# Expert phase: per-tile copies of the second bias, with the weight-copy counts and weight-prefetch waits reworked

A Trainium2 kernel in raw Bass, reviewed for correctness before it was run.

## The reference

~~~python
import numpy as np
import jax
import jax.numpy as jnp
def _softmax(x, axis=-1):
    return jax.nn.softmax(x, axis=axis)
def _gelu(x):
    return jax.nn.gelu(x, approximate=True)
def _silu(x):
    return jax.nn.silu(x)
def _sigmoid(x):
    return jax.nn.sigmoid(x)
def _layernorm(x, axis=-1, eps=1e-05):
    m = jnp.mean(x, axis=axis, keepdims=True)
    v = jnp.var(x, axis=axis, keepdims=True)
    return (x - m) / jnp.sqrt(v + eps)
def _scatter_add(tgt, idx, src, axis=0):
    return tgt.at[idx].add(src)
def _segment_sum(src, seg, n):
    return jax.ops.segment_sum(src, seg, n)
kernel_name = 'mk_gnn_resnorm_d2_gnn_r8_46cb7a'
def setup_inputs(seed: int=0):
    np.random.seed(seed)
    _w = jnp.asarray
    def _rec_inputs():
        import jax
        import jax.numpy as jnp
        _gk = jax.random.key(seed)
        x = -0.0003713 + 1 * jax.random.normal(jax.random.fold_in(_gk, 1), (6250, 256), jnp.float32)
        _s = jax.random.randint(jax.random.fold_in(_gk, 2), (50000,), 0, 6250, jnp.int32)
        _d = jax.random.randint(jax.random.fold_in(_gk, 3), (50000,), 0, 6250, jnp.int32)
        _loop = jnp.arange(6250, dtype=jnp.int32)
        src = jnp.concatenate([_s, _d, _loop])
        dst = jnp.concatenate([_d, _s, _loop])
        _o = jnp.argsort(dst, stable=True)
        src = src[_o]
        dst = dst[_o]
        return (x, src, dst)
    x, src, dst = _rec_inputs()
    def _L0_gnn_setup():
        import jax, jax.numpy as jnp
        import numpy as np
        N, M, E = (6250, 1250, 62500)
        IN_CH, OUT_CH, HEADS = (256, 32, 8)
        NEG_SLOPE = 0.2
        EPS = 1e-16
        key = jax.random.key(seed)
        k1, k2, k3, k4, k5, k6 = jax.random.split(key, 6)
        x = jax.random.normal(k1, (N, IN_CH), dtype=jnp.float32)
        node_idx = jax.random.randint(k2, (E,), 0, N, dtype=jnp.int32)
        edge_idx = jax.random.randint(k3, (E,), 0, M, dtype=jnp.int32)
        hyperedge_index = jnp.stack([node_idx, edge_idx], axis=0)
        hyperedge_attr = jax.random.normal(k4, (M, IN_CH), dtype=jnp.float32)
        W = jax.random.normal(k5, (IN_CH, HEADS * OUT_CH), dtype=jnp.float32) / np.sqrt(IN_CH)
        att = jax.random.normal(k6, (1, HEADS, 2 * OUT_CH), dtype=jnp.float32) / np.sqrt(2 * OUT_CH)
        return {'x': x, 'hyperedge_index': hyperedge_index, 'hyperedge_attr': hyperedge_attr, 'W': W, 'att': att}
    _L0_gnn_all = _L0_gnn_setup()
    _L0_gnn_in = {k: v for k, v in _L0_gnn_all.items() if k in ('hyperedge_attr', 'W', 'att')}
    del _L0_gnn_all
    def _L1_gnn_setup():
        import jax, jax.numpy as jnp
        import numpy as np
        N_NODES = 2048
        N_EDGES = 32768
        D_IN = 256
        D = 256
        H = 512
        E = 64
        TOP_K = 2
        CAP = 1024
        BN_EPS = 1e-05
        def _moe_ff(x, Wg, bg, w1, b1, w2, b2):
            N = x.shape[0]
            logits = x @ Wg + bg
            vals, idx = jax.lax.top_k(logits, TOP_K)
            gates = jax.nn.softmax(vals, axis=-1)
            e_flat = idx.reshape(-1)
            g_flat = gates.reshape(-1)
            tok = jnp.arange(N * TOP_K) // TOP_K
            order = jnp.argsort(e_flat)
            e_s, tok_s, g_s = (e_flat[order], tok[order], g_flat[order])
            counts = jnp.bincount(e_flat, length=E)
            offs = jnp.concatenate([jnp.zeros((1,), counts.dtype), jnp.cumsum(counts)[:-1]])
            rank = jnp.arange(N * TOP_K) - offs[e_s]
            valid = rank < CAP
            slot = jnp.where(valid, e_s * CAP + rank, E * CAP)
            buf = jnp.zeros((E * CAP + 1, D), x.dtype).at[slot].set(x[tok_s])
            h = buf[:E * CAP].reshape(E, CAP, D)
            h1 = jax.nn.gelu(jnp.einsum('ecd,edh->ech', h, w1) + b1[:, None, :], approximate=False)
            h2 = jnp.einsum('ech,ehd->ecd', h1, w2) + b2[:, None, :]
            out_buf = h2.reshape(E * CAP, D)
            y_s = jnp.where(valid[:, None], out_buf[jnp.minimum(slot, E * CAP - 1)], 0.0)
            return jnp.zeros((N, D), x.dtype).at[tok_s].add(g_s[:, None] * y_s)
        def _forward(feats, W_gc, b_gc, W_res, b_res, Wg, bg, w1, b1, w2, b2, gamma, beta, src, dst):
            n = feats.shape[0]
            ones = jnp.ones((src.shape[0],), feats.dtype)
            deg_out = jnp.clip(jax.ops.segment_sum(ones, src, num_segments=n), 1.0)
            deg_in = jnp.clip(jax.ops.segment_sum(ones, dst, num_segments=n), 1.0)
            h = feats * jax.lax.rsqrt(deg_out)[:, None]
            m = jax.ops.segment_sum(h[src], dst, num_segments=n) * jax.lax.rsqrt(deg_in)[:, None]
            gc = m @ W_gc + b_gc
            x = gc + (feats @ W_res + b_res)
            core = _moe_ff(x, Wg, bg, w1, b1, w2, b2)
            y = x + core
            mean = jnp.mean(y, axis=0)
            var = jnp.mean((y - mean) ** 2, axis=0)
            return (y - mean) * jax.lax.rsqrt(var + BN_EPS) * gamma + beta
        key = jax.random.key(seed)
        ks = jax.random.split(key, 16)
        s = lambda d: 1.0 / np.sqrt(d)
        inp = {'feats': jax.random.normal(ks[0], (N_NODES, D_IN), jnp.float32), 'W_gc': jax.random.normal(ks[1], (D_IN, D), jnp.float32) * s(D_IN), 'b_gc': jnp.zeros((D,), jnp.float32), 'W_res': jax.random.normal(ks[2], (D_IN, D), jnp.float32) * s(D_IN), 'b_res': jnp.zeros((D,), jnp.float32), 'Wg': jax.random.normal(ks[3], (D, E), jnp.float32) * s(D), 'bg': jnp.zeros((E,), jnp.float32), 'w1': jax.random.normal(ks[4], (E, D, H), jnp.float32) * s(D), 'b1': jnp.zeros((E, H), jnp.float32), 'w2': jax.random.normal(ks[5], (E, H, D), jnp.float32) * s(H), 'b2': jnp.zeros((E, D), jnp.float32), 'gamma': jnp.ones((D,), jnp.float32), 'beta': jnp.zeros((D,), jnp.float32), 'src': jax.random.randint(ks[6], (N_EDGES,), 0, N_NODES), 'dst': jax.random.randint(ks[7], (N_EDGES,), 0, N_NODES)}
        return inp
    _L1_gnn_all = _L1_gnn_setup()
    _L1_gnn_in = {k: v for k, v in _L1_gnn_all.items() if k in ('W_gc', 'b_gc', 'W_res', 'b_res', 'Wg', 'bg', 'w1', 'b1', 'w2', 'b2', 'gamma', 'beta')}
    del _L1_gnn_all
    return {'x': x, 'src': src, 'dst': dst, 'L0_gnn_hyperedge_attr': _L0_gnn_in['hyperedge_attr'], 'L0_gnn_W': _L0_gnn_in['W'], 'L0_gnn_att': _L0_gnn_in['att'], 'L1_gnn_W_gc': _L1_gnn_in['W_gc'], 'L1_gnn_b_gc': _L1_gnn_in['b_gc'], 'L1_gnn_W_res': _L1_gnn_in['W_res'], 'L1_gnn_b_res': _L1_gnn_in['b_res'], 'L1_gnn_Wg': _L1_gnn_in['Wg'], 'L1_gnn_bg': _L1_gnn_in['bg'], 'L1_gnn_w1': _L1_gnn_in['w1'], 'L1_gnn_b1': _L1_gnn_in['b1'], 'L1_gnn_w2': _L1_gnn_in['w2'], 'L1_gnn_b2': _L1_gnn_in['b2'], 'L1_gnn_gamma': _L1_gnn_in['gamma'], 'L1_gnn_beta': _L1_gnn_in['beta']}
def reference(x, src, dst, L0_gnn_hyperedge_attr, L0_gnn_W, L0_gnn_att, L1_gnn_W_gc, L1_gnn_b_gc, L1_gnn_W_res, L1_gnn_b_res, L1_gnn_Wg, L1_gnn_bg, L1_gnn_w1, L1_gnn_b1, L1_gnn_w2, L1_gnn_b2, L1_gnn_gamma, L1_gnn_beta):
    import jax
    import jax.numpy as jnp
    def _L0_gnn_ref(x, hyperedge_index, hyperedge_attr, W, att):
        import jax, jax.numpy as jnp
        import numpy as np
        N, M, E = (6250, 1250, 62500)
        IN_CH, OUT_CH, HEADS = (256, 32, 8)
        NEG_SLOPE = 0.2
        EPS = 1e-16
        node = hyperedge_index[0]
        edge = hyperedge_index[1]
        num_nodes = x.shape[0]
        num_edges = hyperedge_attr.shape[0]
        xh = (x @ W).reshape(num_nodes, HEADS, OUT_CH)
        eh = (hyperedge_attr @ W).reshape(num_edges, HEADS, OUT_CH)
        x_i = xh[node]
        x_j = eh[edge]
        alpha = jnp.sum(jnp.concatenate([x_i, x_j], axis=-1) * att, axis=-1)
        alpha = jax.nn.leaky_relu(alpha, NEG_SLOPE)
        amax = jax.ops.segment_max(alpha, node, num_segments=num_nodes)
        alpha = jnp.exp(alpha - amax[node])
        asum = jax.ops.segment_sum(alpha, node, num_segments=num_nodes)
        alpha = alpha / (asum[node] + EPS)
        ones = jnp.ones((node.shape[0],), dtype=x.dtype)
        D = jax.ops.segment_sum(ones, node, num_segments=num_nodes)
        Dinv = jnp.where(D > 0, 1.0 / D, 0.0)
        B = jax.ops.segment_sum(ones, edge, num_segments=num_edges)
        Binv = jnp.where(B > 0, 1.0 / B, 0.0)
        msg1 = Binv[edge][:, None, None] * alpha[:, :, None] * x_i
        out_e = jax.ops.segment_sum(msg1, edge, num_segments=num_edges)
        msg2 = Dinv[node][:, None, None] * alpha[:, :, None] * out_e[edge]
        out_n = jax.ops.segment_sum(msg2, node, num_segments=num_nodes)
        return out_n.reshape(num_nodes, HEADS * OUT_CH)
    def _L1_gnn_ref(feats, W_gc, b_gc, W_res, b_res, Wg, bg, w1, b1, w2, b2, gamma, beta, src, dst):
        import jax, jax.numpy as jnp
        import numpy as np
        N_NODES = 2048
        N_EDGES = 32768
        D_IN = 256
        D = 256
        H = 512
        E = 64
        TOP_K = 2
        CAP = 1024
        BN_EPS = 1e-05
        def _moe_ff(x, Wg, bg, w1, b1, w2, b2):
            N = x.shape[0]
            logits = x @ Wg + bg
            vals, idx = jax.lax.top_k(logits, TOP_K)
            gates = jax.nn.softmax(vals, axis=-1)
            e_flat = idx.reshape(-1)
            g_flat = gates.reshape(-1)
            tok = jnp.arange(N * TOP_K) // TOP_K
            order = jnp.argsort(e_flat)
            e_s, tok_s, g_s = (e_flat[order], tok[order], g_flat[order])
            counts = jnp.bincount(e_flat, length=E)
            offs = jnp.concatenate([jnp.zeros((1,), counts.dtype), jnp.cumsum(counts)[:-1]])
            rank = jnp.arange(N * TOP_K) - offs[e_s]
            valid = rank < CAP
            slot = jnp.where(valid, e_s * CAP + rank, E * CAP)
            buf = jnp.zeros((E * CAP + 1, D), x.dtype).at[slot].set(x[tok_s])
            h = buf[:E * CAP].reshape(E, CAP, D)
            h1 = jax.nn.gelu(jnp.einsum('ecd,edh->ech', h, w1) + b1[:, None, :], approximate=False)
            h2 = jnp.einsum('ech,ehd->ecd', h1, w2) + b2[:, None, :]
            out_buf = h2.reshape(E * CAP, D)
            y_s = jnp.where(valid[:, None], out_buf[jnp.minimum(slot, E * CAP - 1)], 0.0)
            return jnp.zeros((N, D), x.dtype).at[tok_s].add(g_s[:, None] * y_s)
        def _forward(feats, W_gc, b_gc, W_res, b_res, Wg, bg, w1, b1, w2, b2, gamma, beta, src, dst):
            n = feats.shape[0]
            ones = jnp.ones((src.shape[0],), feats.dtype)
            deg_out = jnp.clip(jax.ops.segment_sum(ones, src, num_segments=n), 1.0)
            deg_in = jnp.clip(jax.ops.segment_sum(ones, dst, num_segments=n), 1.0)
            h = feats * jax.lax.rsqrt(deg_out)[:, None]
            m = jax.ops.segment_sum(h[src], dst, num_segments=n) * jax.lax.rsqrt(deg_in)[:, None]
            gc = m @ W_gc + b_gc
            x = gc + (feats @ W_res + b_res)
            core = _moe_ff(x, Wg, bg, w1, b1, w2, b2)
            y = x + core
            mean = jnp.mean(y, axis=0)
            var = jnp.mean((y - mean) ** 2, axis=0)
            return (y - mean) * jax.lax.rsqrt(var + BN_EPS) * gamma + beta
        return _forward(feats, W_gc, b_gc, W_res, b_res, Wg, bg, w1, b1, w2, b2, gamma, beta, src, dst)
    edge_index = jnp.stack([src, dst])
    x = _layernorm(x + _L0_gnn_ref(x, edge_index, L0_gnn_hyperedge_attr, L0_gnn_W, L0_gnn_att), axis=-1)
    x = _layernorm(x + _L1_gnn_ref(x, L1_gnn_W_gc, L1_gnn_b_gc, L1_gnn_W_res, L1_gnn_b_res, L1_gnn_Wg, L1_gnn_bg, L1_gnn_w1, L1_gnn_b1, L1_gnn_w2, L1_gnn_b2, L1_gnn_gamma, L1_gnn_beta, src, dst), axis=-1)
    return x
_drawn_inputs = setup_inputs
def setup_inputs(seed=0):
    import zlib
    import numpy as np
    out = dict(_drawn_inputs(seed))
    spreads = {'L1_gnn_b_gc': (0.0, 0.1),
     'L1_gnn_b_res': (0.0, 0.1),
     'L1_gnn_bg': (0.0, 0.1),
     'L1_gnn_b1': (0.0, 0.1),
     'L1_gnn_b2': (0.0, 0.1),
     'L1_gnn_gamma': (1.0, 0.2),
     'L1_gnn_beta': (0.0, 0.1)}
    factors = {'L0_gnn_hyperedge_attr': 8.0, 'L0_gnn_W': 5.096, 'L0_gnn_att': 8.0}
    for name, (base, spread) in spreads.items():
        noise = np.random.default_rng([zlib.crc32(name.encode()), seed]).standard_normal(out[name].shape)
        drawn = base * np.exp(spread * noise) if base else spread * noise
        out[name] = jnp.asarray(drawn.astype(out[name].dtype))
    for name, factor in factors.items():
        out[name] = (out[name] * factor).astype(out[name].dtype)
    return out
~~~

## The kernel before

This version passed the check below.

Parts that the change does not touch are left out, as marked.

~~~python
from contextlib import ExitStack
import concourse.bass as bass
from concourse import mybir
F32 = mybir.dt.float32
F16 = mybir.dt.float16
BF16 = mybir.dt.bfloat16
I32 = mybir.dt.int32
I16 = mybir.dt.int16
ALU = mybir.AluOpType
ACT = mybir.ActivationFunctionType
X = mybir.AxisListType.X
P = 128
NODES, FEAT = 6250, 256
NTILE = -(-NODES // P)
LAST = NODES - (NTILE - 1) * P
EDGES = 106250
STEP = 17
EFULL = EDGES // P
EREST = EDGES - P * EFULL
ECOLS = EFULL + 1
ECOL = -(-ECOLS // 2) * 2
PAIR = 2 * P
NT = -(-2 * (EDGES // PAIR + NTILE) // 16) * 16
NTM = 4 * P
NTT = -(-(EDGES // P + NTILE) // 16) * 16
NTTM = 7 * P
HEADS, CH = 8, 32
HYPER = 1250
HC = HYPER + 1
HCH = 10
SKIP = float(1 << 20)
BANK = 512
EPS_LN = 1e-5
EXPERTS, HID, CAP = 64, 512, 1024
MT = (2 * NODES) // P + EXPERTS
SLOTS = EXPERTS * CAP
ZCOLS = 2048
assert SLOTS * FEAT % (P * ZCOLS) == 0 and NT // 2 <= NTM
MIDDLE = float(29 * 2048)
EQA = NTILE * FEAT * 2 // ECOL
# ... lines 41 to 65 left out
PER = 7
HALVES = 5
EARLY = PER * NTILE
# ... lines 69 to 91 left out
def phase_rank(nc, k):
    with ExitStack() as ctx:
        sb = lambda n, s, d: ctx.enter_context(nc.sbuf_tensor(n, s, d))
        ps = lambda n, s, d: ctx.enter_context(nc.psum_tensor(n, s, d))
        sem = k.sem
        HIGH = 64
        ROWS = HIGH + NTILE
# ... lines 99 to 121 left out
        T = ps("column_totals", [P, 2 * BANK], F32)
        V = ps("slots_by_bucket", [P, 2, 2 * BANK], F32)
# ... lines 124 to 145 left out
        def _(sp):
# ... lines 147 to 151 left out
            for j in range(2):
                sp.dma_start(k.tab[j, :].rearrange("(p t) -> p t", p=P), tabi[0][:, j, :]).then_inc(s_out, 16)
            sp.dma_start(k.tabD[0, :].rearrange("(p t) -> p t", p=P), tabi[1][:, :]).then_inc(s_out, 16)
            sp.wait_ge(s_out, stored)
# ... lines 156 to 281 left out
def phase_project(nc, k):
    with ExitStack() as ctx:
        sb = lambda n, s, d: ctx.enter_context(nc.sbuf_tensor(n, s, d))
        ps = lambda n, s, d: ctx.enter_context(nc.psum_tensor(n, s, d))
        sem = k.sem
        RING = 16
        ROUNDS = ECOL // RING
        HEAD = ECOL - (NTILE // 2) * 2 * RING
        HNT = NT // 2
        W = sb("W", [P, 2, FEAT], F32)
# ... lines 292 to 458 left out
def phase_count(nc, k):
    with ExitStack() as ctx:
        sb = lambda n, s, d: ctx.enter_context(nc.sbuf_tensor(n, s, d))
        sem = k.sem
        Q, U = 4, 5
        edges = k.edgesS
        tab = sb("tabrow", [1, NTM], I32)
        ohn = sb("onehot_node", [P, U, Q, P], BF16)
        ohe = sb("onehot_edge", [P, U, Q, HC], BF16)
# ... lines 468 to 472 left out
        run = ctx.enter_context(nc.psum_tensor("running", [P, 3 * BANK], F32))
# ... lines 474 to 489 left out
        BLOCKS = NT // Q
# ... lines 491 to 493 left out
        def _(sp):
            sp.dma_start(tab[:, :], k.tab[0:1, :]).then_inc(s_in, 16)
            sp.wait_ge(s_z, 7)
            sp.dma_start(k.DS.rearrange("(p t) c -> p t c", p=P), fill[:, :, :]).then_inc(s_fill, 16)
            sp.wait_ge(s_in, loaded)
            with sp.Fori(0, NT // Q) as i:
                for q in range(Q // 2):
                    bucket = sp.value_load(tab[0:1, bass.ds(i * (Q // 2) + q, 1)], min_val=0, max_val=NTILE)
                    sp.wait_ge(s_evac, bucket + 1)
                    sp.sem_inc(s_go, 1)
# ... lines 504 to 573 left out
        def _(act):
# ... lines 575 to 578 left out
            def snapshot(b, u, used):
                ends = act.value_load(k.ends[0:1, bass.ds(b, 1)], min_val=1, max_val=NT)
                act.wait_ge(s_mm, ends + 1)
                if used is not None:
# ... lines 583 to 622 left out
def phase_softmax(nc, k):
    with ExitStack() as ctx:
        sb = lambda n, s, d: ctx.enter_context(nc.sbuf_tensor(n, s, d))
        ps = lambda n, s, d: ctx.enter_context(nc.psum_tensor(n, s, d))
        sem = k.sem
        HALF = HEADS // 2
        CEIL = 1e28
# ... lines 630 to 643 left out
        OE = ps("OE", [P, 2, 3 * BANK], F32)
# ... lines 645 to 833 left out
def phase_messages_back(nc, k):
    with ExitStack() as ctx:
        sb = lambda n, s, d: ctx.enter_context(nc.sbuf_tensor(n, s, d))
        ps = lambda n, s, d: ctx.enter_context(nc.psum_tensor(n, s, d))
        sem = k.sem
        Q, B = 4, 4
        NI = NT // Q
        ROW = FEAT + HEADS
# ... lines 842 to 844 left out
        edges = k.edgesS
        tab = sb("tabrowS", [1, NTM], I32)
        idx = sb("idxS", [P, NT], I32)
        oh = sb("ohS", [P, B, Q, P], F32)
# ... lines 849 to 882 left out
        def _(sp):
            sp.dma_start(Rl[:, :], k.total[:, 0:HYPER]).then_inc(s_in, 16)
            sp.dma_start(tab[:, :], k.tab[1:2, :]).then_inc(s_in, 16)
            sp.wait_ge(s_oe, HCH // 2 + 1)
            sp.dma_start(k.OEB.rearrange("(c p) n -> p c n", p=P), oeb[:, :, :]).then_inc(s_tb, 16)
# ... lines 888 to 959 left out
        def _(act):
# ... lines 961 to 967 left out
            def buckets(n, u):
                at = [act.value_load(tab[0:1, bass.ds(n * (Q // 2) + q, 1)], min_val=0, max_val=NTILE - 1) for q in range(Q // 2)]
                act.wait_ge(s_U, n + 1)
                act.sem_inc(idle["act"], 1)
# ... lines 972 to 1001 left out
        def _(dve):
# ... lines 1003 to 1042 left out
            def buckets(n):
                return [dve.value_load(tab[0:1, bass.ds(n * (Q // 2) + g, 1)], min_val=0, max_val=NTILE - 1) for g in range(Q // 2)]
            def add(n, u, at):
                for g in range(Q // 2):
# ... lines 1047 to 1082 left out
def phase_first_norm(nc, k):
    with ExitStack() as ctx:
        sb = lambda n, s, d: ctx.enter_context(nc.sbuf_tensor(n, s, d))
        ps = lambda n, s, d: ctx.enter_context(nc.psum_tensor(n, s, d))
        sem = k.sem
        K = 7
        NR = NTILE // K
        Wc = sb("W_gc_in", [P, 2, FEAT], F32)
        XB = 4
# ... lines 1092 to 1231 left out
def phase_gather(nc, k):
    with ExitStack() as ctx:
        sb = lambda n, s, d: ctx.enter_context(nc.sbuf_tensor(n, s, d))
        ps = lambda n, s, d: ctx.enter_context(nc.psum_tensor(n, s, d))
        sem = k.sem
        Q, B = 4, 4
        edges, tab, idx = k.edgesT, k.tabT, k.idxT
        oh = sb("ohT", [P, B, Q, P], F32)
        rows = sb("rows", [P, B, Q, FEAT + 1], F32)
# ... lines 1241 to 1266 left out
        NI = NTT // Q
# ... lines 1268 to 1348 left out
        def _(dve):
# ... lines 1350 to 1355 left out
            def add(n, u, more):
                to = [dve.value_load(tab[0:1, bass.ds(n * Q + q, 1)], min_val=0, max_val=NTILE - 1) for q in range(Q)]
                for q in range(Q):
                    m = k.big2[:, bass.ds(to[q], 1), :].rearrange("p a n -> p (a n)")
# ... lines 1360 to 1372 left out
def phase_route(nc, k):
    with ExitStack() as ctx:
        sb = lambda n, s, d: ctx.enter_context(nc.sbuf_tensor(n, s, d))
        ps = lambda n, s, d: ctx.enter_context(nc.psum_tensor(n, s, d))
        sem = k.sem
        G, E = 7, EXPERTS
        NR = NTILE // G
# ... lines 1380 to 1384 left out
        L = sb("L", [P, G, E], F32)
        M = sb("M", [P, G, E], F32)
        pos = sb("pos", [P, G, E], F32)
        A = [sb("A0", [P, NTILE, E], F32), sb("A1", [P, NTILE, E], F32)]
        T = sb("T", [P, 2, G, E], F32)
# ... lines 1390 to 1407 left out
        t2i = sb("t2i", [P, 2, 2], I32)
        b1r = sb("b1r", [EXPERTS, HID], F32)
        p3 = ps("p3", [P, 2, BANK], F32)
        pL = ps("pL", [P, 2, BANK], F32)
# ... lines 1412 to 1506 left out
                        if t + 1 < NTILE and (t + 1) % G:
                            turn(t + 1)
                        logits(t)
                    if r + 1 < NR:
                        turn((r + 1) * G)
                if r:
                    ranks(r - 1)
            pe.matmul(pS[:, 0:E], k.ones[:, :], cum[:, (NR - 1) % 2, G, :], start=True, stop=True).then_inc(s_tot, 1)
            pe.wait_ge(s_b, 16)
            pe.wait_ge(s_x3T, NTILE)
            for c in range(HID // P):
                last = pe.transpose(p3[:, 0, c * E:(c + 1) * E], b1r[:, c * P:(c + 1) * P], k.ident[0:E, 0:E])
            last.then_inc(s_bt, 1)
        @block.scalar
        def _(act):
            act.wait_ge(s_sq, 1)
            act.activation(din[:, :], din[:, :], ACT.Sqrt).then_inc(s_sq, 1)
            for t in range(NTILE):
                act.wait_ge(s_tr3, t + 1)
                if t >= 2:
                    act.wait_ge(s_lg, t - 1)
                act.activation(x3T[:, t % 2, :, :].rearrange("p c n -> p (c n)"), p3[:, t % 2, 0:2 * P], ACT.Copy).then_inc(s_x3T, 1)
            act.wait_ge(s_dv, 1)
            act.activation(k.gate[:, 1, :], v[:, 1, :], ACT.Exp).then_inc(s_ex, 1)
        @block.vector
        def _(dve):
            o = k.order.on(dve)
            wide = lambda t: t.unsqueeze(2).to_broadcast([P, G, E])
            along = lambda t: t.unsqueeze(1).to_broadcast([P, G, E])
            flat = lambda m: m.rearrange("p i e -> p (i e)")
            num = along(k.iota[:, 0:E])
            o(dve.tensor_scalar(din[:, :], k.big2[:, :, FEAT], 1.0, None, ALU.max))
            dve.sem_inc(s_sq, 1)
            dve.memset(zero[:, :], 0.0).then_inc(s_z, 1)
            o(dve.memset(cum[:, 0, 0, :], 0.0))
            dve.wait_ge(s_cst, 3)
            o(dve.tensor_scalar(padskip[:, :], rowmask[:, :], -SKIP, SKIP, ALU.mult, ALU.add))
            dve.wait_ge(s_sq, 2)
            o(dve.reciprocal(din[:, :], din[:, :]))
            dve.wait_ge(s_w, loaded)
            def mix(r):
                dve.wait_ge(s_rr[r % 2], 16 * (r // 2 + 1))
                for t in range(r * G, (r + 1) * G):
                    x = k.big2[:, t, 0:FEAT]
                    dve.scalar_tensor_tensor(x, x, din[:, t:t + 1], rr[:, r % 2, t - r * G, :], ALU.mult, ALU.add).then_inc(s_x3, 1)
            def choose(r):
                u = r % 2
                dve.wait_ge(s_lg, (r + 1) * G)
                o(dve.tensor_tensor(L[:, :, :], pL[:, u, 0:G * E].rearrange("p (i e) -> p i e", e=E), along(bg[:, :]), ALU.add))
                dve.sem_inc(s_L, 1)
                for j in range(2):
                    top = v[:, j, r * G:(r + 1) * G]
                    o(dve.tensor_reduce(top, L[:, :, :], X, ALU.max))
                    o(dve.tensor_tensor(M[:, :, :], L[:, :, :], wide(top), ALU.is_lt))
                    o(dve.scalar_tensor_tensor(M[:, :, :], M[:, :, :], 1024.0, num, ALU.mult, ALU.add))
                    o(dve.tensor_reduce(first[:, :], M[:, :, :], X, ALU.min))
                    o(dve.tensor_tensor(A[j][:, r * G:(r + 1) * G, :], num, wide(first[:, :]), ALU.is_equal))
                    if j == 0:
                        o(dve.scalar_tensor_tensor(L[:, :, :], A[0][:, r * G:(r + 1) * G, :], -1e30, L[:, :, :], ALU.mult, ALU.add))
                    if r == NR - 1:
                        o(dve.tensor_scalar(A[j][:, NTILE - 1, :], A[j][:, NTILE - 1, :], rowmask[:, :], None, ALU.mult))
                o(dve.tensor_tensor(T[:, u, :, :], A[0][:, r * G:(r + 1) * G, :], A[1][:, r * G:(r + 1) * G, :], ALU.add))
                if r:
                    o(dve.tensor_copy(cum[:, u, 0, :], cum[:, 1 - u, G, :]))
                for i in range(G):
                    o(dve.tensor_tensor(cum[:, u, i + 1, :], cum[:, u, i, :], T[:, u, i, :], ALU.add))
                dve.sem_inc(s_A, 1)
            def place(r):
                u = r % 2
                rank = pR[:, u, 0:G * E].rearrange("p (i e) -> p i e", e=E)
                dve.wait_ge(s_pr, r + 1)
                o(dve.tensor_scalar(M[:, :, :], rank, float(CAP), SKIP, ALU.is_ge, ALU.mult))
                o(dve.tensor_tensor(pos[:, :, :], rank, along(ebase[:, :]), ALU.add))
                dve.sem_inc(s_prf, 1)
                o(dve.tensor_tensor(pos[:, :, :], pos[:, :, :], M[:, :, :], ALU.add))
                for j in range(2):
                    o(dve.tensor_tensor(M[:, :, :], A[j][:, r * G:(r + 1) * G, :], pos[:, :, :], ALU.mult))
                    o(dve.tensor_reduce(slot[:, r * G:(r + 1) * G, j], M[:, :, :], X, ALU.add))
                if r == NR - 1:
                    o(dve.tensor_scalar(slot[:, NTILE - 1, :], slot[:, NTILE - 1, :], padskip[:, :], None, ALU.add))
                dve.tensor_copy(sidx[:, r * G:(r + 1) * G, :], slot[:, r * G:(r + 1) * G, :]).then_inc(s_idx, 1)
            mix(0)
            for r in range(NR):
                if r + 1 < NR:
                    mix(r + 1)
                choose(r)
                if r:
                    place(r - 1)
            o(dve.tensor_tensor(v[:, 1, :], v[:, 1, :], v[:, 0, :], ALU.subtract))
            dve.sem_inc(s_dv, 1)
            place(NR - 1)
            dve.wait_ge(s_tot, 1)
            o(dve.tensor_scalar(e3[:, 0, :], pS[:, 0:E], float(CAP), float(P - 1), ALU.min, ALU.add))
            o(dve.tensor_copy(e3i[:, :], e3[:, 0, :]))
            o(dve.tensor_scalar(e3i[:, :], e3i[:, :], 7, None, ALU.arith_shift_right))
            o(dve.tensor_copy(e3[:, 0, :], e3i[:, :]))
            o(dve.tensor_tensor_scan(e3[:, 1, :], k.ones[:, 0:E], e3[:, 0, :], 0.0, ALU.mult, ALU.add))
            o(dve.tensor_tensor(cmp2[:, :, :], e3[:, 1, :].unsqueeze(1).to_broadcast([P, 2, E]),
                                tn2[:, :].unsqueeze(2).to_broadcast([P, 2, E]), ALU.is_le))
            o(dve.tensor_reduce(er[:, :], cmp2[:, :, :], X, ALU.add))
            o(dve.tensor_tensor(cmp2[:, :, :], cmp2[:, :, :], e3[:, 0, :].unsqueeze(1).to_broadcast([P, 2, E]), ALU.mult))
            o(dve.tensor_reduce(sr[:, :], cmp2[:, :, :], X, ALU.add))
            o(dve.tensor_scalar(t2f[:, 0, :], er[:, :], float(E - 1), None, ALU.min))
            o(dve.tensor_tensor(sr[:, :], tn2[:, :], sr[:, :], ALU.subtract))
            o(dve.scalar_tensor_tensor(t2f[:, 1, :], er[:, :], float(CAP // P), sr[:, :], ALU.mult, ALU.add))
            o(dve.tensor_scalar(t2f[:, 1, :], t2f[:, 1, :], float(SLOTS // P), None, ALU.min))
            o(dve.tensor_copy(t2i[:, :, :], t2f[:, :, :]))
            dve.sem_inc(s_tab, 1)
            o(dve.tensor_copy(k.eends[:, :], e3[:, 1, :]))
            dve.wait_ge(s_ex, 1)
            o(dve.tensor_scalar(k.gate[:, 0, :], k.gate[:, 1, :], 1.0, None, ALU.add))
            o(dve.reciprocal(k.gate[:, 0, :], k.gate[:, 0, :]))
            o(dve.tensor_tensor(k.gate[:, 1, :], k.gate[:, 1, :], k.gate[:, 0, :], ALU.mult))
            o(dve.tensor_scalar(low[:, :, :], slot[:, :, :], float(SLOTS), None, ALU.is_lt))
            o(dve.tensor_tensor(k.gate[:, :, :], k.gate[:, :, :], low[:, :, :].rearrange("p i j -> p j i"), ALU.mult))
            o(dve.tensor_tensor(e3[:, 2, :], e3[:, 1, :], e3[:, 0, :], ALU.subtract))
            o(dve.scalar_tensor_tensor(e3[:, 3, :], e3[:, 2, :], float(P), ebase[:, :], ALU.mult, ALU.subtract))
            for j in range(2):
                o(dve.tensor_tensor(A[j][:, :, :], A[j][:, :, :], e3[:, 3, :].unsqueeze(1).to_broadcast([P, NTILE, E]), ALU.mult))
                o(dve.tensor_reduce(move[:, :, j], A[j][:, :, :], X, ALU.add))
            o(dve.tensor_tensor(slot[:, :, :], slot[:, :, :], move[:, :, :], ALU.add))
            o(dve.tensor_tensor(k.gidx[:, :, :], slot[:, :, :], low[:, :, :], ALU.mult))
            dve.wait_ge(s_bt, 1)
            o(dve.tensor_copy(k.b1T[:, :, :].rearrange("p c e -> p (c e)"), p3[:, 0, 0:HID // P * E]))
def phase_experts(nc, k):
    with ExitStack() as ctx:
        sb = lambda n, s, d: ctx.enter_context(nc.sbuf_tensor(n, s, d))
        ps = lambda n, s, d: ctx.enter_context(nc.psum_tensor(n, s, d))
        sem = k.sem
        HK = HID // P
        B, NB = 4, 4
        tab, b1T = k.etabr, k.b1T
        w1r = sb("w1_resident", [P, NB, 2, HID], F32)
        w2r = sb("w2_resident", [P, NB, HK, FEAT], F32)
        b2r = sb("b2_resident", [P, NB, FEAT], F32)
        w1 = sb("w1", [P, 2, 2, HID], F32)
        w2 = sb("w2", [P, 2, HK, FEAT], F32)
        xt = sb("xt", [P, B, FEAT], F32)
        xT = sb("xTe", [P, 2, 2, P], F32)
        hT = sb("hT", [P, 2, HK, P], F32)
        y = sb("ye", [P, 2, FEAT], F32)
        pT = ps("pTe", [P, 2, BANK], F32)
        pH = ps("pH", [P, 2, HK, P], F32)
        pY = ps("pY", [P, 2, BANK], F32)
        s_ld = [sem("expert_loaded%d" % b) for b in range(NB)]
        s_ready = sem("experts_ready")
        s_c1 = sem("first_weights_copied")
        s_c2 = sem("second_weights_copied")
        s_lx = [sem("expert_rows_loaded%d" % b) for b in range(B)]
        s_tr = sem("xt_transposed")
        s_xT = sem("xTe_ready")
        s_h = sem("hidden_summed")
        s_g = sem("gelu_ready")
        s_y = sem("outputs_summed")
        s_yc = sem("outputs_copied")
        s_st = [sem("outputs_stored0"), sem("outputs_stored1")]
        idle = k.idle
        block = ctx.enter_context(nc.Block())
        @block.sync
        def _(sp):
            for e in range(EXPERTS):
                u = e % NB
                if e >= NB:
                    end = sp.value_load(k.eends[0:1, e - NB:e - NB + 1], min_val=0, max_val=MT)
                    sp.wait_ge(s_c1, end + 1)
                    sp.sem_inc(idle["sp"], 1)
                    sp.wait_ge(s_c2, end + 1)
                    sp.sem_inc(idle["sp"], 1)
                sp.dma_start(w1r[:, u, :, :], k.w1[e, :, :].rearrange("(c p) n -> p c n", p=P)).then_inc(s_ld[u], 16)
                sp.dma_start(w2r[:, u, :, :], k.w2[e, :, :].rearrange("(c p) n -> p c n", p=P)).then_inc(s_ld[u], 16)
                if e >= NB:
                    sp.wait_ge(s_yc, end + 2)
                    sp.sem_inc(idle["sp"], 1)
                sp.dma_start(b2r[:, u, :], k.b2[e, :].partition_broadcast(P)).then_inc(s_ld[u], 16)
                if e:
                    sp.wait_ge(s_ld[(e - 1) % NB], 48 * ((e - 1) // NB + 1))
                    sp.sem_inc(s_ready, 1)
            sp.wait_ge(s_ld[(EXPERTS - 1) % NB], 48 * ((EXPERTS - 1) // NB + 1))
            sp.sem_inc(s_ready, 1)
        @block.tensor
        def _(pe):
            pe.sem_inc(s_y, B)
            pe.sem_inc(s_h, 2)
            def turn(t, w, loaded):
                u = w % 2
                pe.wait_ge(s_lx[w], loaded)
                pe.wait_ge(s_xT, t + 1)
                pe.sem_inc(idle["pe"], 1)
                for c in range(2):
                    last = pe.transpose(pT[:, u, c * P:(c + 1) * P], xt[:, w, c * P:(c + 1) * P], k.ident[:, :])
                last.then_inc(s_tr, 1)
            def hidden(t, w):
                u = w % 2
                pe.wait_ge(s_c1, t + 2)
                pe.wait_ge(s_xT, t + 3)
                pe.wait_ge(s_g, t + 1)
                pe.sem_inc(idle["pe"], 1)
                for c in range(HK):
                    for d in range(2):
                        last = pe.matmul(pH[:, u, c, :], w1[:, u, d, c * P:(c + 1) * P], xT[:, u, d, :],
                                         start=(d == 0), stop=(d == 1))
                last.then_inc(s_h, 1)
            def outputs(t, w):
                u = w % 2
                pe.wait_ge(s_yc, t + 1)
                pe.wait_ge(s_c2, t + 2)
                pe.wait_ge(s_g, t + 3)
                pe.sem_inc(idle["pe"], 1)
                for c in range(HK):
                    last = pe.matmul(pY[:, u, 0:FEAT], hT[:, u, c, :], w2[:, u, c, :], start=(c == 0), stop=(c == HK - 1))
                last.then_inc(s_y, 1)
            def step(t, u, i, turning, hiding):
                if turning:
                    turn(t + 2, (u + 2) % B, i * 16 + (32 if u + 2 >= B else 16))
                if hiding:
                    hidden(t + 1, (u + 1) % B)
                outputs(t, u)
            turn(0, 0, 16)
            turn(1, 1, 16)
            hidden(0, 0)
            with pe.Fori(0, MT // B - 1) as i:
                for u in range(B):
                    step(i * B + u, u, i, True, True)
            for t in range(MT // B * B - B, MT):
                step(t, t % B, t // B, t + 2 < MT, t + 1 < MT)
        @block.scalar
        def _(act):
            act.sem_inc(s_g, 2)
            act.sem_inc(s_c2, 1)
            def body(t, u, i):
                e = act.value_load(tab[0:1, bass.ds(t, 1)], min_val=0, max_val=EXPERTS - 1)
                act.wait_ge(s_ready, e + 1)
                act.wait_ge(s_y, t + B - 1)
                act.sem_inc(idle["act"], 1)
                act.activation(w2[:, u % 2, :, :], w2r[:, bass.ds(e % NB, 1), :, :].rearrange("p a c n -> p (a c) n"),
                               ACT.Copy).then_inc(s_c2, 1)
                act.wait_ge(s_h, t + 3)
                act.sem_inc(idle["act"], 1)
                for c in range(HK):
                    last = act.activation(hT[:, u % 2, c, :], pH[:, u % 2, c, :], ACT.Gelu, bias=b1T[:, c, bass.ds(e, 1)])
                last.then_inc(s_g, 1)
            with act.Fori(0, MT // B) as i:
                for u in range(B):
                    body(i * B + u, u, i)
            body(MT - 1, 0, MT // B)
        @block.vector
        def _(dve):
            dve.sem_inc(s_xT, 2)
            dve.sem_inc(s_yc, 2)
            dve.sem_inc(s_c1, 1)
            def weights(t, u):
                e = dve.value_load(tab[0:1, bass.ds(t, 1)], min_val=0, max_val=EXPERTS - 1)
                dve.wait_ge(s_ready, e + 1)
                dve.wait_ge(s_h, t + 1)
                dve.sem_inc(idle["dve"], 1)
                dve.tensor_copy(w1[:, u % 2, :, :], w1r[:, bass.ds(e % NB, 1), :, :].rearrange("p a c n -> p (a c) n")).then_inc(s_c1, 1)
            def rows(t, u):
                dve.wait_ge(s_tr, t + 1)
                dve.wait_ge(s_h, t + 1)
                dve.tensor_copy(xT[:, u % 2, :, :].rearrange("p c n -> p (c n)"), pT[:, u % 2, 0:FEAT]).then_inc(s_xT, 1)
            def outputs(t, u, stored):
                e = dve.value_load(tab[0:1, bass.ds(t, 1)], min_val=0, max_val=EXPERTS - 1)
                dve.wait_ge(s_y, t + B + 1)
                dve.sem_inc(idle["dve"], 1)
                if stored is not None:
                    dve.wait_ge(s_st[u % 2], stored)
                    dve.sem_inc(idle["dve"], 1)
                dve.tensor_tensor(y[:, u % 2, :], pY[:, u % 2, 0:FEAT], b2r[:, bass.ds(e % NB, 1), :].rearrange("p a n -> p (a n)"),
                                  ALU.add).then_inc(s_yc, 1)
            for t in range(2):
                rows(t, t)
                weights(t, t)
            for t in range(B):
                rows(t + 2, t)
                weights(t + 2, t + 2)
                outputs(t, t, 16 * (t // 2) if t >= 2 else None)
            with dve.Fori(1, MT // B - 1) as i:
                for u in range(B):
                    rows(i * B + u + 2, u)
                    weights(i * B + u + 2, u + 2)
                    outputs(i * B + u, u, i * (8 * B) + 16 * (u // 2))
            for t in range(MT // B * B - B, MT):
                if t + 2 < MT:
                    rows(t + 2, t)
                    weights(t + 2, t + 2)
                outputs(t, t, 16 * (t // 2))
        @block.gpsimd
        def _(pool):
            def load(t, u):
                at = pool.value_load(tab[0:1, bass.ds(t + 2 * P, 1)], min_val=0, max_val=SLOTS // P)
                pool.dma_start(xt[:, u, :], k.xbuf[bass.ds(at * P, P), :]).then_inc(s_lx[u], 16)
            def store(t, u):
                pool.wait_ge(s_yc, t + 3)
                pool.sem_inc(idle["pool"], 1)
                pool.dma_start(k.ybuf[bass.ds(t * P, P), :], y[:, u % 2, :]).then_inc(s_st[u % 2], 16)
            for t in range(B):
                load(t, t)
            with pool.Fori(0, MT // B - 1) as i:
                for u in range(B):
                    t = i * B + u
                    pool.wait_ge(s_tr, t + 1)
                    pool.sem_inc(idle["pool"], 1)
                    load(t + B, u)
                    store(t, u)
            for t in range(MT // B * B - B, MT):
                if t + B < MT:
                    pool.wait_ge(s_tr, t + 1)
                    load(t + B, t % B)
                store(t, t)
            for r in range(2):
                pool.wait_ge(s_st[r], 16 * ((MT + 1 - r) // 2))
def phase_last_norm(nc, k):
    with ExitStack() as ctx:
        sb = lambda n, s, d: ctx.enter_context(nc.sbuf_tensor(n, s, d))
        ps = lambda n, s, d: ctx.enter_context(nc.psum_tensor(n, s, d))
        sem = k.sem
        K, B, S = 7, 6, 4
        NR = NTILE // K
        rows = sb("crows", [P, B, 2, FEAT], F32)
        sq = sb("squares", [P, S, FEAT], F32)
        mask = sb("maskL", [P, P], F32)
        gb = sb("gb", [P, 2, FEAT], F32)
        shift = sb("shift", [P, FEAT], F32)
        mean = sb("meanL", [P, FEAT], F32)
        scale = sb("scaleL", [P, FEAT], F32)
        offset = sb("offsetL", [P, FEAT], F32)
        st = sb("row_statsL", [P, NTILE, 6], F32)
        mv = sb("mean_varL", [P, NTILE, 2], F32)
        rstd = sb("rstdL", [P, NTILE], F32)
        nmr = sb("minus_mean", [P, NTILE], F32)
        pc = ps("pc", [P, 3, BANK], F32)
        s_in, loaded = k.inputs(32)
        s_mask = sem("maskL_ready")
        s_g = [sem("y_gathered%d" % b) for b in range(B)]
        s_add = sem("y_added")
        s_y = sem("first_rows_ready")
        s_p = sem("first_rows_summed")
        s_f = sem("y_shifted")
        s_sq = sem("squares_ready")
        s_sum = sem("columns_summed")
        s_v = sem("column_variance_ready")
        s_r = sem("column_deviation_ready")
        s_off = sem("offset_ready")
        s_xo = sem("offset_added")
        s_rv = sem("row_variance_ready")
        s_rd = sem("row_deviation_ready")
        s_n = sem("row_scale_ready")
        s_o = sem("chunk_ready")
        s_out, stored = k.stores(16 * (NR + 1))
        block = ctx.enter_context(nc.Block())
        @block.sync
        def _(sp):
            sp.dma_start(gb[:, 0, :], k.gamma.partition_broadcast(P)).then_inc(s_in, 16)
            sp.dma_start(gb[:, 1, :], k.beta.partition_broadcast(P)).then_inc(s_in, 16)
            for r in range(NR):
                sp.wait_ge(s_o, (r + 1) * K)
                full = K if r < NR - 1 else K - 1
                sp.dma_start(k.out[r * K * P:(r * K + full) * P, :].rearrange("(i p) n -> p i n", p=P),
                             k.big1[:, r * K:r * K + full, :]).then_inc(s_out, 16)
            sp.dma_start(k.out[(NTILE - 1) * P:NODES, :], k.big1[0:LAST, NTILE - 1, :]).then_inc(s_out, 16)
            sp.wait_ge(s_out, stored)
        @block.gpsimd
        def _(pool):
            bound = pool.to_reg(MT * P - 1)
            for t in range(NTILE):
                if t >= B:
                    pool.wait_ge(s_add, 2 * (t - B + 1))
                for j in range(2):
                    pool.indirect_dma_start(rows[:, t % B, j, :], None, k.ybuf[:, :],
                                            bass.IndirectOffsetOnAxis(ap=k.gidx[:, t, j:j + 1], axis=0),
                                            bounds_check=bound).then_inc(s_g[t % B], 16)
                if t == 0:
                    pool.affine_select(out=mask[:, :], in_=k.ones[:, :], compare_op=ALU.is_ge, fill=0.0,
                                       base=LAST - 1, pattern=[[0, P]], channel_multiplier=-1).then_inc(s_mask, 1)
            pool.wait_ge(s_off, 1)
            for r in range(NR):
                x = k.big1[:, r * K:(r + 1) * K, :]
                pool.tensor_tensor(x, x, offset[:, :].unsqueeze(1).to_broadcast([P, K, FEAT]), ALU.add).then_inc(s_xo, 1)
        @block.tensor
        def _(pe):
            for t in range(K):
                pe.wait_ge(s_y, t + 1)
                last = pe.matmul(pc[:, 0, 0:FEAT], k.ones[:, :], k.big2[:, t, 0:FEAT], start=(t == 0), stop=(t == K - 1))
            last.then_inc(s_p, 1)
            for t in range(NTILE):
                last_tile = t == NTILE - 1
                if last_tile:
                    pe.wait_ge(s_mask, 1)
                w = mask if last_tile else k.ones
                pe.wait_ge(s_f, t + 1)
                pe.matmul(pc[:, 1, 0:FEAT], w[:, :], k.big2[:, t, 0:FEAT], start=(t == 0), stop=last_tile)
                pe.wait_ge(s_sq, t + 1)
                pe.matmul(pc[:, 2, 0:FEAT], w[:, :], sq[:, t % S, :], start=(t == 0), stop=last_tile).then_inc(s_sum, 1)
        @block.scalar
        def _(act):
            for t in range(NTILE):
                act.wait_ge(s_f, t + 1)
                if t >= S:
                    act.wait_ge(s_sum, t - S + 1)
                act.activation(sq[:, t % S, :], k.big2[:, t, 0:FEAT], ACT.Square).then_inc(s_sq, 1)
            act.wait_ge(s_v, 1)
            act.activation(scale[:, :], scale[:, :], ACT.Sqrt).then_inc(s_r, 1)
            def root(r):
                act.wait_ge(s_rv, r + 1)
                act.activation(rstd[:, r * K:(r + 1) * K], rstd[:, r * K:(r + 1) * K], ACT.Sqrt).then_inc(s_rd, 1)
# ... lines 1912 to 1979 left out
PHASES = [phase_rank, phase_project, phase_count, phase_softmax, phase_messages_back, phase_first_norm, phase_gather, phase_route,
          phase_experts, phase_last_norm]
def gnn_resnorm_kernel(nc, x, src, dst, attr, W, att, W_gc, b_gc, W_res, b_res, Wg, bg, w1, b1, w2, b2, gamma, beta, out):
    with ExitStack() as ctx:
        k = Ctx()
        k.x, k.src, k.dst, k.attr, k.W, k.att, k.out = x, src, dst, attr, W, att, out
        k.W_gc, k.b_gc, k.W_res, k.b_res, k.Wg, k.bg = W_gc, b_gc, W_res, b_res, Wg, bg
        k.w1, k.b1, k.w2, k.b2, k.gamma, k.beta = w1, b1, w2, b2, gamma, beta
        k.sem = lambda n: ctx.enter_context(nc.semaphore(n))
        early = []
        def early_sem(n):
            early.append(nc.alloc_semaphore(name=n))
# ... lines 1992 to 1996 left out
        k.dram = lambda n, s, d: nc.dram_tensor(n, s, d, kind="Internal").ap()
        sb = lambda n, s, d: ctx.enter_context(nc.sbuf_tensor(n, s, d))
        k.DS = k.dram("slots_by_target", (P * NTT, 2), F32)
        k.tab = k.dram("tile_tables", (2, NTM), I32)
        k.tabD = k.dram("tile_table_by_target", (1, NTTM), I32)
        k.LC = k.dram("negative_log_counts", (NTILE, P, HC), F32)
# ... lines 2003 to 2023 left out
        with sort:
            k.oeT = sort.enter_context(nc.sbuf_tensor("oeT", [P, 2, HCH * P], F32))
            k.edgesS = sort.enter_context(nc.sbuf_tensor("edgesS", [P, NT, 2], F32))
            with ExitStack() as edges:
                eb = lambda n, s, d: edges.enter_context(nc.sbuf_tensor(n, s, d))
# ... lines 2029 to 2033 left out
                with ExitStack() as sources:
                    ub = lambda n, s, d: sources.enter_context(nc.sbuf_tensor(n, s, d))
# ... lines 2036 to 2049 left out
        with ExitStack() as targets:
            tb = lambda n, s, d: targets.enter_context(nc.sbuf_tensor(n, s, d))
# ... lines 2052 to 2056 left out
        k.etabr = sb("expert_table_row", [1, 4 * P], I32)
        k.b1T = sb("b1T", [P, HID // P, EXPERTS], F32)
        k.eends = sb("expert_tile_ends", [P, EXPERTS], I32)
        for phase in PHASES[7:]:
            phase(nc, k)
_INS = ["x", "src", "dst", "L0_gnn_hyperedge_attr", "L0_gnn_W", "L0_gnn_att", "L1_gnn_W_gc", "L1_gnn_b_gc",
        "L1_gnn_W_res", "L1_gnn_b_res", "L1_gnn_Wg", "L1_gnn_bg", "L1_gnn_w1", "L1_gnn_b1", "L1_gnn_w2",
        "L1_gnn_b2", "L1_gnn_gamma", "L1_gnn_beta"]
def kernel(**inputs):
# ... lines 2066 to 2071 left out
    for name in _INS:
        a = _np.ascontiguousarray(inputs[name])
        arrays[f"in_{name}_dram"] = a
        args.append(nc.dram_tensor(f"in_{name}_dram", a.shape, _mybir.dt.from_np(a.dtype), kind="ExternalInput").ap())
    args.append(nc.dram_tensor("out_0_dram", (NODES, FEAT), F32, kind="ExternalOutput").ap())
# ... lines 2077 to 2080 left out
~~~

## The change

The expert phase keeps four resident sets of expert weights and copies each tile's set into small working buffers. This change treats the second bias the same way: `weights` copies it into a four-slot ring `b2`, and `outputs` adds from that ring instead of reading `b2r` through a loaded expert number. `b2r` is then free as soon as the copies are done. The weight loader can therefore drop its wait on `s_yc` and prefetch a whole expert behind `s_c1` and `s_c2` alone.

~~~diff
--- before.py
+++ after.py
@@ -1640,8 +1640,9 @@
         w2r = sb("w2_resident", [P, NB, HK, FEAT], F32)
         b2r = sb("b2_resident", [P, NB, FEAT], F32)
         w1 = sb("w1", [P, 2, 2, HID], F32)
         w2 = sb("w2", [P, 2, HK, FEAT], F32)
+        b2 = sb("b2", [P, B, FEAT], F32)
         xt = sb("xt", [P, B, FEAT], F32)
         xT = sb("xTe", [P, 2, 2, P], F32)
         hT = sb("hT", [P, 2, HK, P], F32)
         y = sb("ye", [P, 2, FEAT], F32)
@@ -1667,17 +1668,14 @@
             for e in range(EXPERTS):
                 u = e % NB
                 if e >= NB:
                     end = sp.value_load(k.eends[0:1, e - NB:e - NB + 1], min_val=0, max_val=MT)
-                    sp.wait_ge(s_c1, end + 1)
+                    sp.wait_ge(s_c1, end * 2 + 1)
                     sp.sem_inc(idle["sp"], 1)
                     sp.wait_ge(s_c2, end + 1)
                     sp.sem_inc(idle["sp"], 1)
                 sp.dma_start(w1r[:, u, :, :], k.w1[e, :, :].rearrange("(c p) n -> p c n", p=P)).then_inc(s_ld[u], 16)
                 sp.dma_start(w2r[:, u, :, :], k.w2[e, :, :].rearrange("(c p) n -> p c n", p=P)).then_inc(s_ld[u], 16)
-                if e >= NB:
-                    sp.wait_ge(s_yc, end + 2)
-                    sp.sem_inc(idle["sp"], 1)
                 sp.dma_start(b2r[:, u, :], k.b2[e, :].partition_broadcast(P)).then_inc(s_ld[u], 16)
                 if e:
                     sp.wait_ge(s_ld[(e - 1) % NB], 48 * ((e - 1) // NB + 1))
                     sp.sem_inc(s_ready, 1)
@@ -1696,9 +1694,9 @@
                     last = pe.transpose(pT[:, u, c * P:(c + 1) * P], xt[:, w, c * P:(c + 1) * P], k.ident[:, :])
                 last.then_inc(s_tr, 1)
             def hidden(t, w):
                 u = w % 2
-                pe.wait_ge(s_c1, t + 2)
+                pe.wait_ge(s_c1, t * 2 + 3)
                 pe.wait_ge(s_xT, t + 3)
                 pe.wait_ge(s_g, t + 1)
                 pe.sem_inc(idle["pe"], 1)
                 for c in range(HK):
@@ -1759,20 +1757,19 @@
                 dve.wait_ge(s_ready, e + 1)
                 dve.wait_ge(s_h, t + 1)
                 dve.sem_inc(idle["dve"], 1)
                 dve.tensor_copy(w1[:, u % 2, :, :], w1r[:, bass.ds(e % NB, 1), :, :].rearrange("p a c n -> p (a c) n")).then_inc(s_c1, 1)
+                dve.tensor_copy(b2[:, u % B, :], b2r[:, bass.ds(e % NB, 1), :].rearrange("p a n -> p (a n)")).then_inc(s_c1, 1)
             def rows(t, u):
                 dve.wait_ge(s_tr, t + 1)
                 dve.wait_ge(s_h, t + 1)
                 dve.tensor_copy(xT[:, u % 2, :, :].rearrange("p c n -> p (c n)"), pT[:, u % 2, 0:FEAT]).then_inc(s_xT, 1)
             def outputs(t, u, stored):
-                e = dve.value_load(tab[0:1, bass.ds(t, 1)], min_val=0, max_val=EXPERTS - 1)
                 dve.wait_ge(s_y, t + B + 1)
-                dve.sem_inc(idle["dve"], 1)
                 if stored is not None:
                     dve.wait_ge(s_st[u % 2], stored)
                     dve.sem_inc(idle["dve"], 1)
-                dve.tensor_tensor(y[:, u % 2, :], pY[:, u % 2, 0:FEAT], b2r[:, bass.ds(e % NB, 1), :].rearrange("p a n -> p (a n)"),
+                dve.tensor_tensor(y[:, u % 2, :], pY[:, u % 2, 0:FEAT], b2[:, u % B, :],
                                   ALU.add).then_inc(s_yc, 1)
             for t in range(2):
                 rows(t, t)
                 weights(t, t)
~~~

## The check

The check is the build for the chip, then a run in the instruction-level simulator with its race detector on. The run must end, and the outputs must be finite and agree with the reference within bounds. The ways it can end:

A. it passes
B. a data race: two accesses to the same memory (SBUF, PSUM or DRAM) that nothing orders, a PSUM bank conflict among them
C. a semaphore race: a wait that different increments can meet, or an increment or clear that is not ordered with a wait and can change what the wait sees
D. deadlock or hang: instructions wait on each other for ever, whether the build finds the cycle, the simulator stops, or the run times out
E. NaN or inf turns up in an output or on the way
F. wrong values: finite, but they differ from the reference by more than the check allows
G. a read of memory that was never written or still holds another tile's data, or an access out of bounds
H. the build refuses the kernel: no space, an operand or instruction that the hardware rules do not allow, or a check of the builder such as low-precision accumulation
I. the chip stops the program with an error

## The review, before the run

**Count of `s_c1`.** The Vector engine starts it at 1, and each `weights(t)` now adds 2, so it reads 2t+3 after `weights(t)`. `pe.wait_ge(s_c1, t * 2 + 3)` is met only after both copies of tile t. The loader's `end * 2 + 1` is reached only after the copies of every tile below `end`. The largest value is 1 + 2·161 = 323. All increments come from one engine in order, so no foreign increment can satisfy a wait early. `phase_route` already increments `s_x3` back to back in the same way.

**`b2r` reuse.** Its only reader is now the second copy in `weights`, which `s_c1` counts. The new load of slot `u` follows `sp.wait_ge(s_c1, end * 2 + 1)`, so dropping the `s_yc` wait leaves no unordered reader. The `s_ld` target of 48 per expert is unchanged.

**`b2` slot mapping.** Writes use u = t modulo 4 everywhere: prologue 0, 1, then 2 to 5; loop `u + 2`; tail `t + 2`. Reads use `u % B` with u = t modulo 4. Every slot is written before it is read, and the shapes are all [128, 256] fp32.

**`b2` read after write, same engine.** The Trainium skill's VectorE page says a same-engine read after write needs a semaphore. A chain exists:
- The copy for t raises `s_c1` to 2t+3, which `hidden(t)` waits for.
- `s_h` at t+3 releases the Gelu, and `s_g` at t+3 releases the PE's `outputs(t)`.
- `s_y` reaches t+B+1, which the Vector `outputs(t)` waits for.

**`b2` write after read, same engine.** This place deserves the least trust. `weights(t+4)` overwrites the slot that `outputs(t)` reads.
- Its `s_h >= t+5` proves `hidden(t+2)`, hence the Vector engine only through `weights(t+2)`, which stands just before `outputs(t)`.
- `rows(t+4)` waits for `turn(t+4)`, which follows the PE's `outputs(t+1)`. That waited for `s_yc >= t+2`, so it proves `outputs(t-1)`.
- The store wait in `outputs(t+1)` proves only `outputs(t-1)` as well.

So only program order on the Vector queue separates the two. At least six Vector instructions stand between them: two row copies, the two copies of `weights(t+3)`, `outputs(t+1)` and the w1 copy of `weights(t+4)`. The PSUM page calls the Vector queue strict FIFO, and the VectorE page says the next op starts after the pipe drains, or earlier where it is not held. The hazard it measures is a late write, not a late read. In-order completion is already relied on: the four Gelus signal only through `last.then_inc(s_g, 1)`. A detector demanding a semaphore even for this direction would object.

Write after write on a slot is proved, because `weights(t+2)` is known complete and so `weights(t)` is too.

**Deadlock.** The loader now depends only on copies of tiles below `end`. `weights` and the scalar body make these copies in tile order, each needing only experts already loaded. The old `s_yc` wait could make `weights(t+2)` depend on a later `outputs`; that dependency is gone. `end` cannot exceed 161.

**Waits in `outputs`.** Two register-valued waits now precede one `idle` increment. `turn` and `hidden` already place two and three there, and `rows` puts two on a static copy. The add itself no longer has a dynamic address.

**Other buffers.** `w1`, `xT`, `y`, `pH` and `pY` keep their waits, with `s_c1` rescaled. PSUM banks are unchanged, and the add still has one PSUM input.

**Space.** The phase needs about 68 KiB per partition including 4 KiB for `b2`. With the two large node buffers at about 50 KiB each plus small tables, it stays near 180 KiB, under the roughly 208 KiB usable. Some allocations are not shown.

**Numerics.** The copy is fp32 to fp32 and the sum is the same.

Chances: A 66%, B 24%, C 2%, D 2%, E 1%, F 1%, G 1%, H 3%, I 0%.

Forecast: A

## The result

The version failed with a data race.

~~~text
RaceCondition: Single-core race (core 0)
WRITE(b2) without proper synchronization with prior op READ(b2) which is DVE instruction #8645, but this WRITE is only synchronized with DVE instructions through #8644.
Prior Instruction I-17721 : DVE TensorTensor wait:S[outputs_summed]>=5 out=[dt.float32@ye_set:[[512, 128], [1, 256]]] in=[dt.float32@pY_set:[[1024, 128], [1, 256]], dt.float32@b2_set:[[1024, 128], [1, 256]]] op=AluOpType.add  update:S[outputs_copied]++1
Current Instruction I-17783 : DVE TensorCopy out=[dt.float32@b2_set:[[1024, 128], [1, 256]]] in=[dt.float32@b2_resident_set:R[DVE_tmp_17788][[1024, 128], [1, 256]]]  update:S[first_weights_copied]++1
~~~

## The repair

A later version passed the same check. Against the failing version:

~~~diff
--- before.py
+++ after.py
@@ -1746,42 +1746,45 @@
             with act.Fori(0, MT // B) as i:
                 for u in range(B):
                     body(i * B + u, u, i)
             body(MT - 1, 0, MT // B)
         @block.vector
         def _(dve):
             dve.sem_inc(s_xT, 2)
             dve.sem_inc(s_yc, 2)
             dve.sem_inc(s_c1, 1)
-            def weights(t, u):
+            def weights(t, u, first=False):
                 e = dve.value_load(tab[0:1, bass.ds(t, 1)], min_val=0, max_val=EXPERTS - 1)
                 dve.wait_ge(s_ready, e + 1)
                 dve.wait_ge(s_h, t + 1)
                 dve.sem_inc(idle["dve"], 1)
                 dve.tensor_copy(w1[:, u % 2, :, :], w1r[:, bass.ds(e % NB, 1), :, :].rearrange("p a c n -> p (a c) n")).then_inc(s_c1, 1)
+                if not first:
+                    dve.wait_ge(s_yc, t - 1)
+                    dve.sem_inc(idle["dve"], 1)
                 dve.tensor_copy(b2[:, u % B, :], b2r[:, bass.ds(e % NB, 1), :].rearrange("p a n -> p (a n)")).then_inc(s_c1, 1)
             def rows(t, u):
                 dve.wait_ge(s_tr, t + 1)
                 dve.wait_ge(s_h, t + 1)
                 dve.tensor_copy(xT[:, u % 2, :, :].rearrange("p c n -> p (c n)"), pT[:, u % 2, 0:FEAT]).then_inc(s_xT, 1)
             def outputs(t, u, stored):
                 dve.wait_ge(s_y, t + B + 1)
                 if stored is not None:
                     dve.wait_ge(s_st[u % 2], stored)
                     dve.sem_inc(idle["dve"], 1)
                 dve.tensor_tensor(y[:, u % 2, :], pY[:, u % 2, 0:FEAT], b2[:, u % B, :],
                                   ALU.add).then_inc(s_yc, 1)
             for t in range(2):
                 rows(t, t)
-                weights(t, t)
+                weights(t, t, True)
             for t in range(B):
                 rows(t + 2, t)
-                weights(t + 2, t + 2)
+                weights(t + 2, t + 2, t + 2 < B)
                 outputs(t, t, 16 * (t // 2) if t >= 2 else None)
             with dve.Fori(1, MT // B - 1) as i:
                 for u in range(B):
                     rows(i * B + u + 2, u)
                     weights(i * B + u + 2, u + 2)
                     outputs(i * B + u, u, i * (8 * B) + 16 * (u // 2))
             for t in range(MT // B * B - B, MT):
                 if t + 2 < MT:
                     rows(t + 2, t)
~~~

## Which parts matter

Each of these was run through the same check:

- only the part of the repair at lines 1755 to 1755 (from `def weights(t, u):`) of the failing version: failed with a data race, as before
- the repair without its part at lines 1761 to 1761 (from `dve.tensor_copy(b2[:, u % B, :], b2r[:, bass.ds(e % NB, 1), :].rearran`) of the failing version: failed with a data race, as before
- the repair without its part at lines 1775 to 1778 (from `weights(t, t)`) of the failing version: was refused by the build ("ValueError: I-17648: sem-ge-imm wait on semaphore #181 (outputs_copied) compares with -1, which the hardware reads as unsigned 4294967295. A wait value must be between 0 and 2147483647. /   line 2078, in kernel: r = _run(nc, [arrays], core_ids=[0])")

## Why

**The fault.** The change makes `b2` a four-slot ring that the Vector engine both fills and reads, with no wait placed to order a slot's read before the next write of that slot. The read is the add in `outputs(t)`, with the operand `b2[:, u % B, :]`. The next write is the added `dve.tensor_copy(b2[:, u % B, :], ...)` in `weights(t + 4)`.

**The pair in the message.** The prior add carries `wait:S[outputs_summed]>=5`. `outputs` waits for `t + B + 1`, which is t+5, so this is `outputs(0)` of the unrolled prologue. It reads slot 0. The next copy into slot 0 in code order is that of `weights(4, 4)`, two prologue trips later.

**What that copy knows.**
- `dve.wait_ge(s_h, t + 1)` asks for 5. `s_h` starts at 2, so 5 means `hidden(2)` is done.
- `hidden(2)` waited for `s_c1` at 2·2+3 = 7, the second increment of `weights(2)`.
- The copy that gives that increment stands directly before `outputs(0)` in Vector order. This fits the message: ordered through #8644, while the read is #8645.

**The other chains stop no later.**
- `rows(4)` needs `turn(4)`, which follows the PE's `outputs(1)`. That waited for `s_yc >= 2`, which `dve.sem_inc(s_yc, 2)` alone meets.
- `turn(4)` also needs `load(4)`, which the pool issues before `store(0)`, the first instruction there to wait for `outputs(0)`.
- `outputs(1)` has `stored` as `None`, so it waits for no store.
- The loader's waits depend on `k.eends`. The message shows that they did not order this pair.

The same counting with t in place of 0, the loader's waits aside, leaves every later reuse one instruction short. The tool stopped at the first pair, so the later ones are by argument.

**The repair.** `dve.wait_ge(s_yc, t - 1)` before the `b2` copy is what removes the fault. `outputs(t - 4)` raises `s_yc` to (t-4)+3 = t-1, so the wait is met exactly when the last reader of that slot has completed. For `weights(4)` it asks for 3, which `outputs(0)` supplies. This is a true ordering edge, not a way around the checker. It cannot hang on its own account, since `outputs(t - 4)` stands earlier in the same Vector queue.

**What the runs of parts decide.**
- The signature line alone, with `first=False`, still races.
- Everything but the part that holds the wait still races. So that part is necessary.
- Without the flags at the calls, the build refuses a wait that compares with -1. That is t = 0. The flags make the wait buildable; they order nothing.

For t = 1 to 3 the wait would ask for 0, 1 and 2, which the initial increment of 2 covers, and the slots have no earlier reader. Skipping those three is therefore a convenience (not run).

The part with the wait also holds `dve.sem_inc(idle["dve"], 1)`. Whether that line is needed was not run apart.

The rescaled `s_c1` waits, the dropped `s_yc` wait in the loader and the slot arithmetic needed no mending. They stand unchanged in the version that passes.

## On a chip

Probably only the checker objects. The Trainium skill's PSUM page calls the Vector queue strict FIFO, and its VectorE page says the next op does not start until the pipe empties, or earlier where it is not held, while by the code six Vector instructions stand between the add's read and the overwriting copy. The same-engine hazard measured there is a stale read after a write; an early overwrite of an earlier instruction's pending read is not measured, and no chip run is shown.

## The review in hindsight

The review named the cause and chose another letter. It called the `b2` write after read the place of least trust, and derived that the later copy "proves `hidden(t+2)`, hence the Vector engine only through `weights(t+2)`, which stands just before `outputs(t)`". That is the #8644 against #8645 of the message.

The next finding, "So only program order on the Vector queue separates the two", was right as well. What went wrong was to weigh it by "The hazard it measures is a late write, not a late read." That argues about silicon, while the check asks whether an awaited completion orders the two accesses.

The precedent offered, "In-order completion is already relied on: the four Gelus signal only through `last.then_inc(s_g, 1)`", does not fit. There one increment, which a reader waits for, vouches for earlier instructions of its engine. Here none of the chains counted above that reach the overwriting copy waits for an increment at or after `outputs(t)`.

The code gave a warning. Before the change `w1`, `xT` and `y` were written by the Vector engine and read by the PE or a DMA, and `w2` and `hT` were written by the Scalar engine and read by the PE. `b2` is the first buffer in this phase with writer and reader on one engine, so nothing on the Vector engine in this phase that passed showed program order to be enough. By the review's own count the missing edge was one wait, `s_yc >= t - 1`.

## What to carry to other kernels

When a change adds a ring that one engine both writes and reads, count the reuse direction as well: find the awaited semaphore value that proves the last reader of the slot is done. Program order, even with several instructions between, did not satisfy this race detector. Here the detector took the completion increment of a Vector instruction to vouch for the Vector instructions up to it, so a chain that ends one instruction before the reader proves nothing about the reader. When the missing wait has the form t minus a constant, skip it for the first trips where it would be negative, after checking that their slots have no earlier reader: the build refused a wait that compares with -1.
